# A change to a kernel

A Trainium2 kernel in raw Bass. Each change is traced through the code before it is run; then its result is given, and at the end why.

## The inputs

From the reference program:

~~~python
kernel_name = 'mk_gnn_resnorm_d1_gnn_r8_4009f9'
~~~

The reference program's inputs, by name, type and shape:

~~~text
x: float32 [12500, 128]
src: int32 [200000]
dst: int32 [200000]
L0_gnn_c1_wl: float32 [128, 128]
L0_gnn_c1_bl: float32 [128]
L0_gnn_c1_wr: float32 [128, 128]
L0_gnn_c1_br: float32 [128]
L0_gnn_c1_att: float32 [4, 32]
L0_gnn_c1_bias: float32 [128]
L0_gnn_c2_wl: float32 [128, 128]
L0_gnn_c2_bl: float32 [128]
L0_gnn_c2_wr: float32 [128, 128]
L0_gnn_c2_br: float32 [128]
L0_gnn_c2_att: float32 [4, 32]
L0_gnn_c2_bias: float32 [128]
L0_gnn_f1_w1: float32 [128, 512]
L0_gnn_f1_b1: float32 [512]
L0_gnn_f1_w2: float32 [512, 128]
L0_gnn_f1_b2: float32 [128]
L0_gnn_f2_w1: float32 [128, 512]
L0_gnn_f2_b1: float32 [512]
L0_gnn_f2_w2: float32 [512, 128]
L0_gnn_f2_b2: float32 [128]
L0_gnn_ln1_g: float32 [128]
L0_gnn_ln1_b: float32 [128]
L0_gnn_ln2_g: float32 [128]
L0_gnn_ln2_b: float32 [128]
~~~

## The kernel

This version passes the check below. Parts that the changes do not touch are left out, as marked.

~~~python
from contextlib import ExitStack
import concourse.bass as bass
from concourse import mybir
F32 = mybir.dt.float32
BF16 = mybir.dt.bfloat16
I32 = mybir.dt.int32
I16 = mybir.dt.int16
ALU = mybir.AluOpType
ACT = mybir.ActivationFunctionType
AX_X = mybir.AxisListType.X
DVE = mybir.EngineType.DVE
PE = mybir.EngineType.PE
P = 128
N = 12500
D = 128
H, C = 4, 32
F = 512
E = 200000
TILES = -(-N // P)
NP = TILES * P
CHUNKS = -(-E // P)
G = 16
# ... lines 23 to 25 left out
Q = 4
NQ = G // Q
W = D + H
RING = 3
BIG = 1.0e30
RESET = -1.0e38
EPS = 1e-5
SLOPE = 0.2
SLOT = G + 1
BT = 7
BATCHES = TILES // BT
FB = F // P
assert STEPS >= CHUNKS + TILES - 1 and GROUPS * G == STEPS and BATCHES * BT == TILES
def wait(eng, sem, value):
    if isinstance(value, int) and value <= 0:
        return
    eng.wait_ge(sem, value)
def hold(eng, sem, value, passed):
    wait(eng, sem, value)
    eng.sem_inc(passed, 1)
def build(nc, a, out):
    top = ExitStack()
    with top:
        def sb(name, shape, dt):
            return top.enter_context(nc.sbuf_tensor(name, shape, dt))
        def sem(name):
            return top.enter_context(nc.semaphore(name))
        xl_table = nc.dram_tensor("xl_table", [NP, D], F32).ap()
        flag_rows = nc.dram_tensor("flag_rows", [STEPS, 2 * P], BF16).ap()
        tile_of_step = nc.dram_tensor("tile_of_step", [SB, P], F32).ap()
        tile_offsets = nc.dram_tensor("tile_offsets", [2, STEPS + 1], I32).ap()
        m = {}
        m["xr3"] = sb("xr3", [P, TILES * 3 * D], BF16)
        m["sums"] = sb("sums", [P, TILES * W], F32)
        m["srcs"] = sb("srcs", [P, STEPS + 2 * G], I16)
        m["dloc"] = sb("dloc", [P, STEPS], BF16)
        m["resets"] = sb("resets", [P, STEPS], BF16)
        m["ident"] = sb("ident", [P, P], F32)
        m["ident16"] = sb("ident16", [P, P], BF16)
# ... lines 65 to 71 stand in the diff
        project_input(nc, a, m, xl_table)
        edges(nc, a, m, 1, xl_table, flag_rows, tile_offsets)
        dense(nc, a, m, 1, xl_table, None)
        edges(nc, a, m, 2, xl_table, flag_rows, tile_offsets)
        dense(nc, a, m, 2, None, out)
class Area:
    def __init__(self, work):
        self.work, self.at = work, 0
    def take(self, columns, dt=F32):
        size = {F32: 4, I32: 4, BF16: 2, I16: 2}[dt]
        words = -(-columns * size // 4)
        v = self.work[:, self.at:self.at + words]
        self.at += words
        assert self.at <= self.work.shape[1], self.at
        return v if dt == F32 else v.bitcast(dt)[:, 0:columns]
def prepare(nc, a, m, flag_rows, tile_of_step, tile_offsets):
    ctx = ExitStack()
    with ctx:
        def sem(name):
            return ctx.enter_context(nc.semaphore("p_" + name))
        area = Area(m["work"])
# ... lines 93 to 97 left out
        before = area.take(CHUNKS)
# ... lines 99 to 106 left out
        prep2 = area.at
        area2 = Area(m["work"])
        area2.at = prep2
# ... lines 110 to 118 left out
        loaded, iotas, stair = sem("loaded"), sem("iotas"), sem("stair")
        ident0, gathered, tiles_out, tiles_in = sem("ident0"), sem("gathered"), sem("tiles_out"), sem("tiles_in")
        turned, moved, rows_out, flags_out, v = sem("turned"), sem("moved"), sem("rows_out"), sem("flags_out"), sem("v")
        tables, tT, tC = sem("tables"), sem("tT"), sem("tC")
        block = ctx.enter_context(nc.Block())
        @block.sync
        def _(sp):
            sp.dma_start(last_dst, a["last_dst"].partition_broadcast(P)).then_inc(loaded, 16)
            sp.wait_ge(tC, 1)
            sp.dma_start(tile_of_step, tcol[0:SB, :]).then_inc(tiles_out, 16)
            sp.wait_ge(tiles_out, 16)
            sp.dma_start(tiles_b, tile_of_step.rearrange("k p -> (k p)").partition_broadcast(P)).then_inc(tiles_in, 16)
            sp.wait_ge(rows_out, 1)
            sp.dma_start(tile_offsets.rearrange("a b -> (a b)").partition_broadcast(1), trow[0:1, :]).then_inc(flags_out, 16)
            sp.wait_ge(tables, 1)
            sp.dma_start(flag_rows.rearrange("(k p) f -> p k f", p=P),
                         flags.rearrange("p (k f) -> p k f", k=SB)).then_inc(flags_out, 16)
            sp.wait_ge(flags_out, 32)
        @block.gpsimd
        def _(pool):
# ... lines 139 to 141 left out
            nc.gpsimd.memset(m["ident"][:, :], 0.0).then_inc(ident0, 1)
            pool.wait_ge(ident0, 1)
            nc.gpsimd.affine_select(out=m["ident"][:, :], in_=m["ident"][:, :], compare_op=ALU.not_equal,
                                    fill=1.0, base=0, pattern=[[-1, P]], channel_multiplier=1).then_inc(ident0, 1)
            pool.wait_ge(stair, 1)
            for k in range(SB):
                for rows, name in ((src_i, "src_chunks"), (dst_i, "dst_chunks")):
                    nc.gpsimd.indirect_dma_start(
                        out=rows[:, k * P:(k + 1) * P], out_offset=None, in_=a[name],
                        in_offset=bass.IndirectOffsetOnAxis(ap=chunk_idx[:, k:k + 1], axis=0)).then_inc(gathered, 16)
            pool.wait_ge(gathered, 32 * SB)
        @block.vector
        def _(dve):
            n = [0]
            def link(ins):
                n[0] += 1
                ins.then_inc(v, 1)
                dve.wait_ge(v, n[0])
            dve.wait_ge(ident0, 2)
            link(nc.vector.tensor_copy(m["ident16"][:, :], m["ident"][:, :]))
            dve.wait_ge(iotas, 3)
            link(nc.vector.tensor_copy(m["iota_row"][:, :], iota_i))
# ... lines 164 to 169 left out
            link(nc.vector.tensor_tensor(end_step, end_step, chunk_f, ALU.add))
            for k in range(SB):
                link(nc.vector.tensor_scalar(before, end_step, step_no[:, k:k + 1], None, ALU.is_lt))
                link(nc.vector.tensor_reduce(chunk_of[:, k:k + 1], before, axis=AX_X, op=ALU.add))
            link(nc.vector.tensor_tensor(tile_of, step_no, chunk_of, ALU.subtract))
            link(nc.vector.tensor_scalar(tile_of, tile_of, float(TILES - 1), None, ALU.min))
# ... lines 176 to 183 left out
            link(nc.vector.tensor_scalar(m["resets"][:, :], m["resets"][:, :], RESET, None, ALU.mult))
            link(nc.vector.memset(trow[0:1, :], 0))
            link(nc.vector.tensor_scalar(trow[0:1, 1:STEPS + 1], tiles_b[0:1, :], float(3 * D), None, ALU.mult))
            nc.vector.tensor_scalar(trow[0:1, STEPS + 2:2 * STEPS + 2], tiles_b[0:1, :], float(W), None,
# ... lines 188 to 191 left out
            for k in range(SB):
                c = slice(k * P, (k + 1) * P)
                link(nc.vector.tensor_scalar(dloc_f[:, c], dst_f[:, c], tile_base[:, k:k + 1], None, ALU.subtract))
# ... lines 195 to 200 left out
            nc.vector.tensor_scalar(f4[:, :, 0, :], f4[:, :, 0, :], RESET, None, ALU.mult).then_inc(tables, 1)
            nc.vector.tensor_copy(dloc_f[:, 0:1], dloc_f[:, 0:1]).then_inc(turned, 1)
            for k in range(SB):
                dve.wait_ge(moved, k + 1)
                c = slice(k * P, (k + 1) * P)
                link(nc.vector.tensor_copy(m["srcs"][:, c], ps[k % 2][:, 0:P]))
                nc.vector.tensor_copy(m["dloc"][:, c], ps[k % 2][:, P:2 * P]).then_inc(turned, 1)
        @block.tensor
        def _(pe):
            pe.wait_ge(ident0, 2)
            pe.wait_ge(stair, 1)
            nc.tensor.transpose(ps[0][0:SB, 0:P], tile_of, m["ident"][:, :]).then_inc(tT, 1)
            pe.wait_ge(tC, 1)
            for k in range(SB):
                pe.wait_ge(turned, max(1, k))
                c = slice(k * P, (k + 1) * P)
                nc.tensor.transpose(ps[k % 2][:, 0:P], src_f[:, c], m["ident"][:, :])
                nc.tensor.transpose(ps[k % 2][:, P:2 * P], dloc_f[:, c], m["ident"][:, :]).then_inc(moved, 1)
def load_projection(sp, a, m, layer, sem):
    c = f"c{layer}_"
    sp.dma_start(m["wproj"][:, 0:D], a[c + "wl"]).then_inc(sem, 16)
    sp.dma_start(m["wproj"][:, D:2 * D], a[c + "wr"]).then_inc(sem, 16)
# ... lines 223 to 229 stand in the diff
def project_input(nc, a, m, xl_table):
    ctx = ExitStack()
    with ctx:
        def sem(name):
            return ctx.enter_context(nc.semaphore("i_" + name))
        area = Area(m["work"])
        xT = [area.take(BT * P) for _ in range(2)]
        both = [area.take(BT * 2 * D) for _ in range(2)]
        ps = [ctx.enter_context(nc.psum_tensor(f"i_ps{i}", [P, 512], F32)) for i in range(2)]
        w_in, x_in, att0 = sem("w_in"), [sem("x_in0"), sem("x_in1")], sem("att0")
        made, added, hi, mid, rest1, low, stored, both_free = (
            sem(s) for s in ("made", "added", "hi", "mid", "rest1", "low", "stored", "both_free"))
        block = ctx.enter_context(nc.Block())
        x3 = parts_view(m)
        @block.sync
        def _(sp):
            sp.wait_ge(att0, 1)
            load_projection(sp, a, m, 1, w_in)
            with sp.Fori(0, BATCHES // 2) as it:
                for b in range(2):
                    k = it * 2 + b
                    sp.wait_ge(made, k * BT + BT)
                    sp.dma_start(xT[b], a["xT"][:, bass.ds(k * (BT * P), BT * P)]).then_inc(x_in[b], 16)
        @block.gpsimd
        def _(pool):
            nc.gpsimd.memset(m["att"][:, :], 0.0).then_inc(att0, 1)
            with pool.Fori(0, BATCHES // 2) as it:
                for b in range(2):
                    k = it * 2 + b
                    pool.wait_ge(added, k * BT + (BT + 2))
                    pool.dma_start(xl_table[bass.ds(k * (BT * P), BT * P), :].rearrange("(t p) d -> p t d", p=P),
# ... lines 261 to 264 left out
        def _(pe):
# ... lines 266 to 276 left out
        def _(dve):
# ... lines 278 to 280 left out
            with dve.Fori(0, BATCHES // 2) as it:
                for b in range(2):
                    k = it * 2 + b
                    b3 = both[b].rearrange("p (t d) -> p t d", t=BT)
                    for j in range(BT):
# ... lines 286 to 289 left out
                        nc.vector.tensor_tensor(b3[:, j, :], ps[(b * BT + j) % 2][:, 0:2 * D], m["bproj"][:, :],
                                                ALU.add).then_inc(added, 1)
                    rest = b3[:, :, D:2 * D]
                    tiles = bass.ds(k * BT, BT)
                    dve.wait_ge(hi, k + 1)
                    nc.vector.tensor_tensor(rest, rest, x3[:, tiles, 0, :], ALU.subtract).then_inc(rest1, 1)
                    dve.wait_ge(mid, k + 1)
                    nc.vector.tensor_tensor(x3[:, tiles, 2, :], rest, x3[:, tiles, 1, :], ALU.subtract).then_inc(low, 1)
        @block.scalar
        def _(act):
            with act.Fori(0, BATCHES // 2) as it:
                for b in range(2):
                    k = it * 2 + b
                    rest = both[b].rearrange("p (t d) -> p t d", t=BT)[:, :, D:2 * D]
                    tiles = bass.ds(k * BT, BT)
                    act.wait_ge(added, k * BT + (BT + 2))
                    nc.scalar.copy(x3[:, tiles, 0, :], rest).then_inc(hi, 1)
                    act.wait_ge(rest1, k + 1)
                    nc.scalar.copy(x3[:, tiles, 1, :], rest).then_inc(mid, 1)
def edges(nc, a, m, layer, xl_table, flag_rows, tile_offsets):
    ctx = ExitStack()
    with ctx:
        sems = []
        def sem(name):
            sems.append(nc.alloc_semaphore(f"e{layer}_{name}"))
            return sems[-1]
        def pb(name):
            return ctx.enter_context(nc.psum_tensor(f"e{layer}_{name}", [P, 512], F32))
        area = Area(m["work"])
        xg = [area.take(G * W).rearrange("p (s w) -> p s w", s=G) for _ in range(RING)]
        sel = [area.take(G * P, BF16).rearrange("p (s n) -> p s n", s=G) for _ in range(RING)]
        selT = [area.take(G * P, BF16).rearrange("p (s e) -> p s e", s=G) for _ in range(RING)]
        sel32 = area.take(G * P).rearrange("p (s n) -> p s n", s=G)
        flags = [area.take(2 * P, BF16) for _ in range(RING)]
# ... lines 324 to 333 stand in the diff
        absent = area.take(G)
        found = area.take(H * SLOT)
        upto = area.take(H * SLOT)
        upmax = area.take(H * SLOT)
        reset = area.take(H * SLOT + 1)
        rest = area.take(H * G)
        mx3 = area.take(G * 3 * H, BF16)
        mx = area.take(G * H)
        diff = area.take(G * H)
        grow = area.take(2 * H)
        z_ps = [pb("z0"), pb("z1")]
# ... lines 345 to 368 stand in the diff
        def over_groups(eng, body, head, tail):
            for g in range(head):
                body(g, g // RING, g % RING)
            loops = (tail - head) // RING
            with eng.Fori(0, loops) as it:
                for u in range(RING):
                    body(it * RING + (head + u), it + (head + u) // RING, (head + u) % RING)
            for g in range(head + loops * RING, tail):
                body(g, g // RING, g % RING)
        def over_iterations(eng, body):
            loops = (GROUPS - 3) // RING
            body(0, 0, 0, old=False)
            body(1, 0, 1)
            with eng.Fori(0, loops) as it:
                for u in range(RING):
                    body(it * RING + (2 + u), it + (2 + u) // RING, (2 + u) % RING)
            for g in range(2 + loops * RING, GROUPS):
                body(g, g // RING, g % RING, ahead=(g < GROUPS - 1))
            body(GROUPS, GROUPS // RING, GROUPS % RING, new=False, ahead=False)
        @block.sync
        def _(sp):
            def load(g, r, b):
                wait(sp, folded, g * FOLDS + (1 - 3) * FOLDS)
                for k in range(H + 1):
                    sp.dma_start(flags[b][k * G:(k + 1) * G, :],
                                 flag_rows[bass.ds(g * G, G), :]).then_inc(control[b], 16)
                sp.dma_start(offs[b][0:1, :].rearrange("p (w s) -> p w s", w=2),
                             tile_offsets[:, bass.ds(g * G, SLOT)].rearrange("(p w) s -> p w s", p=1)
                             ).then_inc(control[b], 16)
            over_groups(sp, load, 3, GROUPS)
        CONTROL = 16 * (H + 2)
        @block.gpsimd
        def _(pool):
            def gather(g, r, b):
                hold(pool, idx_ready, g + 1, passed)
                for s in range(G):
                    if s % Q == 0:
                        if not isinstance(g, int) or g >= RING:
                            hold(pool, summed, (g - RING) * (G // 2) + (s + Q) // 2, passed)
                    nc.gpsimd.indirect_dma_start(
                        out=xg[b][:, s, 0:D], out_offset=None, in_=xl_table,
                        in_offset=bass.IndirectOffsetOnAxis(ap=idx[b][:, s:s + 1], axis=0)
                    ).then_inc(gathered[b][s // Q], 16)
            over_groups(pool, gather, 3, GROUPS)
        @block.tensor
# ... lines 414 to 431 stand in the diff
                    zs = z_ps[q % 2][:, k * P:(k + 1) * P]
                    nc.tensor.matmul(zs, xg[b][:, s, 0:D], ident[:, :], is_transpose=True, start=True, stop=False)
                    for i in range(3):
                        last_i = nc.tensor.matmul(zs, m["xr3"][:, bass.ds(tiles[s % (G // 2)] + i * D, D)], selT[b][:, s, :],
                                                  start=False, stop=(i == 2))
                last_i.then_inc(z_summed, 1)
# ... lines 438 to 449 stand in the diff
                if p % 2 == 0:
                    pe.wait_ge(sel32_made, g * NQ + (p // 2 + 1))
                wait(pe, folded, g * FOLDS + (2 * p - 3) if p >= 3 else (g - 1) * FOLDS + (G - 3 + 2 * p))
                for s in (2 * p, 2 * p + 1):
                    i = nc.tensor.matmul(o_ps[(b * (G // 2) + p) % 3][:, (s % 2) * W:(s % 2 + 1) * W], sel32[:, s, :],
                                         xg[b][:, s, :], start=True, stop=True)
                i.then_inc(summed, 1)
            def load_tiles(g, r, b, half):
                hold(pe, control[b], r * CONTROL + CONTROL, passed)
                _, tiles = nc.values_load_multi_w_load_instructions(
                    offs[b][0:1, 1 + half * (G // 2):1 + (half + 1) * (G // 2)], engines=(PE,), min_val=0,
                    max_val=(TILES - 1) * 3 * D,
                    skip_runtime_bounds_check_because="the tile is held below TILES")
                return tiles
            def body(g, r, b, new=True, old=True, ahead=True):
                h, c = g - 1, (b + RING - 1) % RING
                g1, r1, b1 = g + 1, r + (b + 1) // RING, (b + 1) % RING
                if new:
# ... lines 468 to 481 stand in the diff
                    pe.wait_ge(last_split, h + 1)
                    for s in range(G):
                        cols = slice(s * 3 * (H + 1), (s + 1) * 3 * (H + 1))
                        i = nc.tensor.matmul(seen_ps[:, cols], sel[c][:, s, :], last3[:, cols],
                                             start=True, stop=True)
                    i.then_inc(found_made, 1)
# ... lines 488 to 493 stand in the diff
                        i = nc.tensor.matmul(mx_ps[:, s * 3 * H:(s + 1) * 3 * H], selT[c][:, s, :],
                                             mx3[:, s * 3 * H:(s + 1) * 3 * H], start=True, stop=True)
                    i.then_inc(mx_picked, 1)
# ... lines 497 to 533 stand in the diff
                wait(act, z_scored, n - 1)
                nc.scalar.activation(z[q % 2], z_ps[q % 2][:, :], ACT.Copy, scale=SLOPE).then_inc(z_scaled, 1)
            def widen_sel(g, b, q):
                wait(act, summed, (g - 1) * (G // 2) + 2 * (q + 1))
                nc.scalar.copy(sel32[:, q * Q:(q + 1) * Q, :], sel[b][:, q * Q:(q + 1) * Q, :]
                               ).then_inc(sel32_made, 1)
            def body(g, r, b, new=True, old=True, ahead=True):
                h, c = g - 1, (b + RING - 1) % RING
                g1, b1 = g + 1, (b + 1) % RING
# ... lines 543 to 552 stand in the diff
                    widen_sel(h, c, 0)
# ... lines 554 to 585 stand in the diff
            found3 = found.rearrange("p (h s) -> p h s", s=SLOT)
            upmax3 = upmax.rearrange("p (h s) -> p h s", s=SLOT)
# ... lines 588 to 602 stand in the diff
            def body(g, r, b, new=True, old=True, ahead=True):
                h, c = g - 1, (b + RING - 1) % RING
                done = [0]
                def mark(ins):
                    done[0] += 1
# ... lines 608 to 634 stand in the diff
                    link(nc.vector.tensor_scalar(absent, seen3[:, :, H], BIG, -BIG, ALU.mult, ALU.add))
                    link(nc.vector.tensor_tensor(found3[:, :, 1:SLOT],
                                                 seen3[:, :, 0:H].rearrange("p s h -> p h s"),
                                                 absent.unsqueeze(1).to_broadcast([P, H, G]), ALU.add))
# ... lines 639 to 667 stand in the diff
                    msg4 = carried[:, 0:D].rearrange("p (h c) -> p h c", h=H)
                    mark(nc.vector.tensor_tensor(msg4, msg4, grow[:, H:2 * H].unsqueeze(2).to_broadcast([P, H, C]),
                                                 ALU.mult))
                    nc.vector.tensor_tensor(carried[:, D:W], carried[:, D:W], grow[:, H:2 * H],
                                            ALU.mult).then_inc(folded, 1)
                    dve.wait_ge(weights, h + 1)
                def weight_messages(p):
                    x4 = xg[c][:, p * 2:p * 2 + 2, 0:D].rearrange("p s (h c) -> p s h c", h=H)
                    nc.vector.tensor_tensor(
                        x4, x4, xg[c][:, p * 2:p * 2 + 2, D:W].unsqueeze(3).to_broadcast([P, 2, H, C]),
                        ALU.mult).then_inc(messages, 1)
                def fold(s):
                    if s % 2 == 0:
                        dve.wait_ge(summed, h * (G // 2) + (s // 2 + 1))
                    dve.wait_ge(folded, h * FOLDS + (s + 1))
                    to = m["sums"][:, bass.ds(tiles[s + 1], W)]
                    nc.vector.tensor_tensor(to, to, o_ps[(c * (G // 2) + s // 2) % 3][:, (s % 2) * W:(s % 2 + 1) * W],
                                            ALU.add).then_inc(folded, 1)
                if old:
                    weight_messages(0)
                    weight_messages(1)
                    weight_messages(2)
                    settle()
# ... lines 691 to 703 stand in the diff
                assert not old or done[0] == CHAIN, done[0]
            nc.vector.memset(m["sums"][:, :], 0.0).then_inc(zeroed, 1)
# ... lines 706 to 713 stand in the diff
            over_iterations(dve, body)
    nc.clear_and_free_semaphores(sems)
    nc.all_engine_barrier()
def dense(nc, a, m, layer, xl_table, out):
    final = out is not None
    ctx = ExitStack()
    with ctx:
        def sem(name):
            return ctx.enter_context(nc.semaphore(f"d{layer}_{name}"))
        area = Area(m["work"])
        B = BT * P
        h = area.take(B)
        hT = area.take(B)
        u = area.take(FB * Q * P).rearrange("p (f n) -> p f n", f=FB)
        y = area.take(B)
        yT = area.take(B)
        xres = area.take(B)
        both = area.take(BT * 2 * D)
        w1 = area.take(F)
        w2 = area.take(F).rearrange("p (f d) -> p f d", f=FB)
        b1 = area.take(FB)
# ... lines 735 to 743 left out
        HALVES = ((0, Q), (Q, BT))
        names = ("weights_in", "x_in", "h_made", "h_turned", "hT_kept", "u_made", "u_kept", "y_made", "y_added",
                 "chain", "var_made", "dev_made", "normed", "y_turned", "yT_kept", "projected", "added",
                 "hi", "rest1", "mid", "low", "stored", "att0", "passed", "y_free")
        (weights_in, x_in, h_made, h_turned, hT_kept, u_made, u_kept, y_made, y_added, chain, var_made, dev_made,
         normed, y_turned, yT_kept, projected, added, hi, rest1, mid, low, stored, att0, passed, y_free) = (sem(s) for s in names)
        CHAIN = 3 + 3 + 4 + (3 if final else 0)
# ... lines 751 to 754 left out
        sums3 = m["sums"][:, :].rearrange("p (t w) -> p t w", w=W)
        f_, l_ = f"f{layer}_", f"ln{layer}_"
        def rows_of(dram, k):
            return dram[bass.ds(k * B, B), :].rearrange("(t p) d -> p t d", p=P)
        @block.sync
        def _(sp):
            sp.dma_start(w1, a[f_ + "w1"]).then_inc(weights_in, 16)
            sp.dma_start(w2, a[f_ + "w2"].rearrange("(f p) d -> p f d", p=P)).then_inc(weights_in, 16)
            sp.dma_start(b1, a[f_ + "b1"]).then_inc(weights_in, 16)
            for k, name in enumerate((f"c{layer}_bias", f_ + "b2", l_ + "g", l_ + "b")):
                sp.dma_start(rows[:, k, :], a[name].partition_broadcast(P)).then_inc(weights_in, 16)
            if not final:
                load_projection(sp, a, m, 2, weights_in)
            else:
                with sp.Fori(0, BATCHES) as k:
                    sp.wait_ge(h_made, k + 1)
                    sp.dma_start(xres.rearrange("p (t d) -> p t d", t=BT), rows_of(a["x"], k)).then_inc(x_in, 16)
        @block.gpsimd
        def _(pool):
# ... lines 774 to 784 left out
        def _(pe):
            ident = m["ident"][:, :]
            pe.wait_ge(weights_in, LOADS + (0 if final else 16 * (4 + H)))
            def turn(src, done):
                for n, (lo, hi_) in enumerate(HALVES):
                    for j in range(lo, hi_):
                        i = nc.tensor.transpose(turn_ps[n][:, (j - lo) * P:(j - lo + 1) * P],
                                                src[:, j * P:(j + 1) * P], ident)
                    i.then_inc(done, 1)
            with pe.Fori(0, BATCHES) as k:
                pe.wait_ge(h_made, k + 1)
                turn(h, h_turned)
                for n, (lo, hi_) in enumerate(HALVES):
# ... lines 798 to 805 left out
                    for j in range(lo, hi_):
                        at = slice((j - lo) * P, (j - lo + 1) * P)
                        for f in range(FB):
                            i = nc.tensor.matmul(y_ps[n][:, at], u[:, f, at], w2[:, f, :],
# ... lines 810 to 820 left out
        def _(act):
            act.wait_ge(weights_in, LOADS + (0 if final else 16 * (4 + H)))
            with act.Fori(0, BATCHES) as k:
                for n, (lo, hi_) in enumerate(HALVES):
                    act.wait_ge(h_turned, k * 2 + (n + 1))
                    nc.scalar.copy(hT[:, lo * P:hi_ * P], turn_ps[n][:, 0:(hi_ - lo) * P]).then_inc(hT_kept, 1)
                for n, (lo, hi_) in enumerate(HALVES):
                    if n:
                        act.wait_ge(y_made, k * 2 + 1)
                    for f in range(FB):
                        act.wait_ge(u_made, k * 2 * FB + (n * FB + f + 1))
                        nc.scalar.activation(u[:, f, 0:(hi_ - lo) * P], u_ps[f][:, 0:(hi_ - lo) * P], ACT.Relu,
                                             bias=b1[:, f:f + 1]).then_inc(u_kept, 1)
# ... lines 834 to 836 left out
                if not final:
                    for n, (lo, hi_) in enumerate(HALVES):
                        act.wait_ge(y_turned, k * 2 + (n + 1))
                        nc.scalar.copy(yT[:, lo * P:hi_ * P], turn_ps[n][:, 0:(hi_ - lo) * P]).then_inc(yT_kept, 1)
                    rest = both.rearrange("p (t d) -> p t d", t=BT)[:, :, D:2 * D]
                    tiles = bass.ds(k * BT, BT)
                    act.wait_ge(added, k * BT + BT)
                    nc.scalar.copy(x3[:, tiles, 0, :], rest).then_inc(hi, 1)
                    act.wait_ge(rest1, k + 1)
                    nc.scalar.copy(x3[:, tiles, 1, :], rest).then_inc(mid, 1)
        @block.vector
        def _(dve):
# ... lines 849 to 857 left out
            with dve.Fori(0, BATCHES) as k:
                done = [0]
                def link(ins):
                    done[0] += 1
                    ins.then_inc(chain, 1)
                    dve.wait_ge(chain, k * CHAIN + done[0])
                def normalize(r, affine):
# ... lines 865 to 867 left out
                    dve.sem_inc(passed, 1)
# ... lines 869 to 874 left out
                    for j in range(BT):
                        ins = nc.vector.tensor_scalar(y3[:, j, :], y3[:, j, :], norm3[:, j, 0:1], dev[:, j:j + 1],
                                                      ALU.subtract, ALU.mult)
                    if not affine:
                        ins.then_inc(normed, 1)
                    else:
                        link(ins)
                        link(nc.vector.tensor_tensor(y3, y3, all_tiles(2), ALU.mult))
                        nc.vector.tensor_tensor(y3, y3, all_tiles(3), ALU.add).then_inc(normed, 1)
                sums = sums3[:, bass.ds(k * BT, BT), :]
                den3 = den.rearrange("p (t h) -> p t h", h=H)
                link(nc.vector.tensor_scalar(den3, sums[:, :, D:W], 1e-16, None, ALU.add))
                link(nc.vector.reciprocal(den, den))
                link(nc.vector.tensor_tensor(
                    h.rearrange("p (t h c) -> p t h c", t=BT, h=H),
                    sums[:, :, 0:D].rearrange("p t (h c) -> p t h c", h=H),
                    den3.unsqueeze(3).to_broadcast([P, BT, H, C]), ALU.mult))
                nc.vector.tensor_tensor(h3, h3, all_tiles(0), ALU.add).then_inc(h_made, 1)
                if final:
                    dve.wait_ge(y_free, k + 1)
                for n, (lo, hi_) in enumerate(HALVES):
                    dve.wait_ge(y_made, k * 2 + (n + 1))
                    link(nc.vector.tensor_tensor(y[:, lo * P:hi_ * P], y_ps[n][:, 0:(hi_ - lo) * P],
                                                 h[:, lo * P:hi_ * P], ALU.add))
                link(nc.vector.tensor_tensor(y3, y3, all_tiles(1), ALU.add))
                normalize(0, True)
                if final:
                    dve.wait_ge(normed, k * NORMS + 1)
                    dve.wait_ge(x_in, k * 16 + 16)
                    link(nc.vector.tensor_tensor(y, y, xres, ALU.add))
                    normalize(1, False)
                else:
                    dve.wait_ge(projected, k + 1)
                    b3 = both.rearrange("p (t d) -> p t d", t=BT)
                    for j in range(BT):
                        nc.vector.tensor_tensor(b3[:, j, :], u_ps[j % FB][:, (j // FB) * 2 * D:(j // FB + 1) * 2 * D],
                                                m["bproj"][:, :], ALU.add).then_inc(added, 1)
                    rest = b3[:, :, D:2 * D]
                    tiles = bass.ds(k * BT, BT)
                    dve.wait_ge(hi, k + 1)
                    nc.vector.tensor_tensor(rest, rest, x3[:, tiles, 0, :], ALU.subtract).then_inc(rest1, 1)
                    dve.wait_ge(mid, k + 1)
                    nc.vector.tensor_tensor(x3[:, tiles, 2, :], rest, x3[:, tiles, 1, :], ALU.subtract).then_inc(low, 1)
                    dve.wait_ge(low, k + 1)
                    dve.wait_ge(stored, k * 16 + 16)
                assert done[0] == CHAIN, (done[0], CHAIN)
def kernel(**inputs):
# ... lines 922 to 933 left out
    for k, v in given.items():
        if k in ("x", "src", "dst"):
            continue
        if k.endswith("_att"):
            v = v.reshape(H * C, 1)
# ... lines 939 to 945 left out
    build(nc, a, out)
    r = run_bass_kernel_spmd(nc, [{"in_" + k: v for k, v in arrays.items()}], core_ids=[0])
    return r.results[0]["out"][:N]
~~~

## The check

Each version is built for the chip and then run in the instruction-level simulator with its race detector on. The run must end, and the outputs must be finite and agree with the reference within bounds. A version can fail by a data race, a semaphore race, a deadlock, NaN or inf, wrong values, a read of memory that it has not written, or a refusal by the build. The simulator fills memory that was never written with NaN and refuses most reads of bytes that still belong to an earlier tile.

## Change 1, to the kernel above

~~~diff
--- before.py
+++ after.py
@@ -65,7 +65,7 @@
         m["iota_row"] = sb("iota_row", [P, P], BF16)
         m["wproj"] = sb("wproj", [P, 2 * D], F32)
         m["bproj"] = sb("bproj", [P, 2 * D], F32)
-        m["att"] = sb("att", [P, H], F32)
+        m["att"] = sb("att", [P, G * H + G - 1], F32)
         WORK = 72384
         m["work"] = sb("work", [P, WORK // 4], F32)
         prepare(nc, a, m, flag_rows, tile_of_step, tile_offsets)
@@ -223,7 +223,8 @@
     sp.dma_start(m["bproj"][:, 0:D], a[c + "bl"].partition_broadcast(P)).then_inc(sem, 16)
     sp.dma_start(m["bproj"][:, D:2 * D], a[c + "br"].partition_broadcast(P)).then_inc(sem, 16)
     for h in range(H):
-        sp.dma_start(m["att"][h * C:(h + 1) * C, h:h + 1], a[c + "att"][h * C:(h + 1) * C, :]).then_inc(sem, 16)
+        sp.dma_start(m["att"][h * C:(h + 1) * C, (h + 1) * G - 1:(h + 1) * G],
+                     a[c + "att"][h * C:(h + 1) * C, :]).then_inc(sem, 16)
     return 16 * (4 + H)
 def parts_view(m):
     return m["xr3"][:, :].rearrange("p (t i d) -> p t i d", i=3, d=D)
@@ -324,10 +325,9 @@
         idx = [area.take(G, I32) for _ in range(RING)]
         offs = [area.take(2 * SLOT, I32) for _ in range(RING)]
         z = [area.take(Q * P) for _ in range(2)]
-        scores = area.take(G * H)
+        scores = area.take(P)
         running = area.take(P)
         last = area.take(P)
-        lastT = area.take(G * (H + 1))
         last3 = area.take(G * 3 * (H + 1), BF16)
         lrest = area.take(G * (H + 1))
         seen = area.take(G * (H + 1))
@@ -345,24 +345,22 @@
         t_ps = ctx.enter_context(nc.psum_tensor(f"e{layer}_t", [P, 1024], BF16))
         score_ps, small_ps = pb("scores"), pb("small")
         o_ps = [pb("o0"), pb("o1"), pb("o2")]
-        turned_ps = small_ps[:, 0:P]
-        lastT_ps = small_ps[:, P:P + G * (H + 1)]
-        at = P + G * (H + 1)
-        seen_ps = small_ps[:, at:at + G * 3 * (H + 1)]
-        mx_ps = small_ps[:, 0:G * 3 * H]
+        scoresT_ps = small_ps[:, 0:G * H]
+        lastT_ps = small_ps[:, G * H:G * (2 * H + 1)]
+        seen_ps = small_ps[:, G * (2 * H + 1):G * (2 * H + 1 + 3 * (H + 1))]
+        mx_ps = small_ps[:, G * H:G * 4 * H]
         gathered = [[sem(f"gathered{b}_{q}") for q in range(NQ)] for b in range(RING)]
         control = [sem(f"control{b}") for b in range(RING)]
         idx_ready = sem("idx_ready")
         sel_built, selT_turned, selT_made = sem("sel_built"), sem("selT_turned"), sem("selT_made")
         z_summed, z_scaled, z_rect, z_scored = sem("z_summed"), sem("z_scaled"), sem("z_rect"), sem("z_scored")
-        scores_kept, turned, last_made, last_turned, last_kept = (
-            sem("scores_kept"), sem("turned"), sem("last_made"), sem("last_turned"), sem("last_kept"))
-        last_high, last_split, sel32_made = sem("last_high"), sem("last_split"), sem("sel32_made")
+        scores_kept, last_made, last_turned = sem("scores_kept"), sem("last_made"), sem("last_turned")
+        last_split, sel32_made = sem("last_split"), sem("sel32_made")
         found_made, mx_made, mx_picked, chain = sem("found_made"), sem("mx_made"), sem("mx_picked"), sem("chain")
         grow_in, grown, diff_made, weights = sem("grow_in"), sem("grown"), sem("diff_made"), sem("weights")
         messages, summed, folded, zeroed = sem("messages"), sem("summed"), sem("folded"), sem("zeroed")
         passed = sem("passed")
-        CHAIN = 16
+        CHAIN = 17
         FOLDS = G + 1
         block = ctx.enter_context(nc.Block())
         r0 = m["resets"]
@@ -414,18 +412,18 @@
         def _(pe):
             ident = m["ident"]
             ident16 = m["ident16"]
-            def turn_sel(g, b, q):
-                n = g * NQ + q
-                pe.wait_ge(sel_built, 2 * n + 2)
+            def turn_sel(g, b, half):
+                n = g * 2 + half
+                pe.wait_ge(sel_built, g * G + (half + 1) * (G // 2))
                 wait(pe, selT_made, n)
-                for k in range(Q):
-                    i = nc.tensor.transpose(t_ps[:, k * P:(k + 1) * P], sel[b][:, q * Q + k, :],
+                for k in range(G // 2):
+                    i = nc.tensor.transpose(t_ps[:, k * P:(k + 1) * P], sel[b][:, half * (G // 2) + k, :],
                                             ident16[:, :])
                 i.then_inc(selT_turned, 1)
             def sum_z(g, r, b, q, tiles):
                 n = g * NQ + q
                 hold(pe, gathered[b][q], r * (16 * Q) + 16 * Q, passed)
-                pe.wait_ge(selT_made, n + 1)
+                pe.wait_ge(selT_made, g * 2 + (q // 2 + 1))
                 wait(pe, z_rect, n - 1)
                 for k in range(Q):
                     s = q * Q + k
@@ -438,12 +436,11 @@
             def score(g, q):
                 n = g * NQ + q
                 pe.wait_ge(z_rect, n + 1)
-                if q == 0:
-                    wait(pe, scores_kept, g)
                 for k in range(Q):
                     s = q * Q + k
-                    i = nc.tensor.matmul(score_ps[:, s:G * H:G], z[q % 2][:, k * P:(k + 1) * P], m["att"][:, :],
-                                         start=True, stop=True)
+                    i = nc.tensor.matmul(score_ps[0:G * H, 0:P],
+                                         m["att"][:, G - 1 - s:G - 1 - s + G * H], z[q % 2][:, k * P:(k + 1) * P],
+                                         start=(s == 0), stop=(s == G - 1))
                 i.then_inc(z_scored, 1)
             def weigh(g, b, p):
                 pe.wait_ge(messages, g * (G // 2) + (p + 1))
@@ -468,14 +465,12 @@
                     tiles = load_tiles(g, r, b, 1)
                 if old:
                     hold(pe, scores_kept, h + 1, passed)
-                    nc.tensor.transpose(turned_ps[0:G * H, :], scores, ident[:, :]).then_inc(turned, 1)
-                if new:
-                    score(g, 0)
-                if old:
+                    nc.tensor.transpose(scoresT_ps, scores[0:G * H, :], ident[0:G * H, 0:G * H])
                     pe.wait_ge(last_made, h + 1)
                     nc.tensor.transpose(lastT_ps, last[0:G * (H + 1), :], ident[0:G * (H + 1), 0:G * (H + 1)]
                                         ).then_inc(last_turned, 1)
                 if new:
+                    score(g, 0)
                     sum_z(g, r, b, 2, tiles)
                     score(g, 1)
                 if old:
@@ -488,6 +483,8 @@
                 if new:
                     sum_z(g, r, b, 3, tiles)
                     score(g, 2)
+                if ahead:
+                    turn_sel(g1, b1, 0)
                 if old:
                     pe.wait_ge(mx_made, h + 1)
                     for s in range(G):
@@ -497,37 +494,29 @@
                 if new:
                     score(g, 3)
                 if ahead:
+                    turn_sel(g1, b1, 1)
                     tiles = load_tiles(g1, r1, b1, 0)
                 for p in range(G // 2):
                     if old:
                         weigh(h, c, p)
-                    if ahead and p == 3:
-                        turn_sel(g1, b1, 0)
-                    if ahead and p == 4:
+                    if ahead and p == 2:
                         sum_z(g1, r1, b1, 0, tiles)
                     if ahead and p == 5:
-                        turn_sel(g1, b1, 1)
-                    if ahead and p == 6:
                         sum_z(g1, r1, b1, 1, tiles)
-                if ahead:
-                    turn_sel(g1, b1, 2)
-                    turn_sel(g1, b1, 3)
             tiles = load_tiles(0, 0, 0, 0)
-            for q in range(2):
-                turn_sel(0, 0, q)
+            turn_sel(0, 0, 0)
             for q in range(2):
                 sum_z(0, 0, 0, q, tiles)
-            for q in range(2, NQ):
-                turn_sel(0, 0, q)
+            turn_sel(0, 0, 1)
             over_iterations(pe, body)
         @block.scalar
         def _(act):
             def make_idx(g, b):
                 nc.scalar.copy(idx[b], m["srcs"][:, bass.ds(g * G, G)]).then_inc(idx_ready, 1)
-            def keep_selT(g, b, q):
-                act.wait_ge(selT_turned, g * NQ + (q + 1))
-                nc.scalar.copy(selT[b][:, q * Q:(q + 1) * Q, :],
-                               t_ps[:, 0:Q * P].rearrange("p (s e) -> p s e", s=Q)).then_inc(selT_made, 1)
+            def keep_selT(g, b, half):
+                act.wait_ge(selT_turned, g * 2 + (half + 1))
+                nc.scalar.copy(selT[b][:, half * (G // 2):(half + 1) * (G // 2), :],
+                               t_ps[:, :].rearrange("p (s e) -> p s e", e=P)).then_inc(selT_made, 1)
             def scale_z(g, q):
                 n = g * NQ + q
                 act.wait_ge(z_summed, n + 1)
@@ -543,10 +532,8 @@
                 if ahead:
                     make_idx(g + 2, (b + 2) % RING)
                 if old:
-                    act.wait_ge(last_turned, h + 1)
-                    nc.scalar.copy(last3.rearrange("p (s i h) -> p i h s", i=3, h=H + 1)[:, 0],
-                                   lastT_ps.rearrange("p (h s) -> p h s", s=G)).then_inc(last_high, 1)
-                    nc.scalar.copy(lastT, lastT_ps).then_inc(last_kept, 1)
+                    act.wait_ge(z_scored, h * NQ + NQ)
+                    nc.scalar.copy(scores[0:G * H, :], score_ps[0:G * H, 0:P]).then_inc(scores_kept, 1)
                 if new:
                     scale_z(g, 2)
                 if old:
@@ -554,32 +541,28 @@
                     widen_sel(h, c, 1)
                 if new:
                     scale_z(g, 3)
+                if ahead:
+                    keep_selT(g1, b1, 0)
                 if old:
                     act.wait_ge(grow_in, h + 1)
                     nc.scalar.activation(grow[:, H:2 * H], grow[:, 0:H], ACT.Exp).then_inc(grown, 1)
                     act.wait_ge(diff_made, h + 1)
                     nc.scalar.activation(xg[c][:, :, D:W], diff.rearrange("p (s h) -> p s h", h=H),
                                          ACT.Exp).then_inc(weights, 1)
+                if ahead:
+                    keep_selT(g1, b1, 1)
+                if old:
                     widen_sel(h, c, 2)
                     widen_sel(h, c, 3)
-                if new:
-                    act.wait_ge(z_scored, g * NQ + NQ)
-                    nc.scalar.copy(scores, score_ps[:, 0:G * H]).then_inc(scores_kept, 1)
                 if ahead:
-                    keep_selT(g1, b1, 0)
                     scale_z(g1, 0)
-                    keep_selT(g1, b1, 1)
                     scale_z(g1, 1)
-                    keep_selT(g1, b1, 2)
-                    keep_selT(g1, b1, 3)
             make_idx(0, 0)
             make_idx(1, 1)
-            for q in range(2):
-                keep_selT(0, 0, q)
+            keep_selT(0, 0, 0)
             for q in range(2):
                 scale_z(0, q)
-            for q in range(2, NQ):
-                keep_selT(0, 0, q)
+            keep_selT(0, 0, 1)
             over_iterations(act, body)
         @block.vector
         def _(dve):
@@ -588,15 +571,13 @@
             reset3 = reset[:, 0:H * SLOT].rearrange("p (h s) -> p h s", s=SLOT)
             seen3 = seen.rearrange("p (s h) -> p s h", h=H + 1)
             last4 = last3.rearrange("p (s i h) -> p i h s", i=3, h=H + 1)
-            lastT3 = lastT.rearrange("p (h s) -> p h s", s=G)
+            lastT3 = lastT_ps.rearrange("p (h s) -> p h s", s=G)
             lrest3 = lrest.rearrange("p (h s) -> p h s", s=G)
             mx4 = mx3.rearrange("p (s i h) -> p i h s", i=3, h=H)
             rest3 = rest.rearrange("p (h s) -> p h s", s=G)
-            def build_sel(g, b, p):
-                for k in range(2):
-                    i = nc.vector.tensor_scalar(sel[b][:, p * 2 + k, :], m["iota_row"][:, :],
-                                                m["dloc"][:, bass.ds(g * G + (p * 2 + k), 1)], None, ALU.is_equal)
-                i.then_inc(sel_built, 1)
+            def build_sel(g, b, s):
+                nc.vector.tensor_scalar(sel[b][:, s, :], m["iota_row"][:, :],
+                                        m["dloc"][:, bass.ds(g * G + s, 1)], None, ALU.is_equal).then_inc(sel_built, 1)
             def rectify(g, q):
                 dve.wait_ge(z_scaled, g * NQ + (q + 1))
                 nc.vector.tensor_tensor(z[q % 2], z_ps[q % 2][:, :], z[q % 2], ALU.max).then_inc(z_rect, 1)
@@ -608,27 +589,37 @@
                     ins.then_inc(chain, 1)
                 def settle():
                     dve.wait_ge(chain, h * CHAIN + done[0])
+                built = [0]
+                def build(count):
+                    for _ in range(count if ahead else 0):
+                        build_sel(g + 1, (b + 1) % RING, built[0])
+                        built[0] += 1
                 def link(ins):
                     mark(ins)
+                    build(min(1, G - built[0]))
                     settle()
                 if old:
                     mark(nc.vector.tensor_copy(
                         reset3[:, :, 1:SLOT],
                         r0[:, bass.ds(h * G, G)].unsqueeze(1).to_broadcast([P, H, G])))
                     dve.wait_ge(control[c], (r if c < b else r - 1) * CONTROL + CONTROL)
-                    dve.wait_ge(turned, h + 1)
+                    dve.wait_ge(z_scored, h * NQ + NQ)
                     link(nc.vector.tensor_tensor_scan(running[0:G * H, :], flags[c][0:G * H, 0:P],
-                                                      turned_ps[0:G * H, :], RESET, ALU.add, ALU.max))
+                                                      score_ps[0:G * H, 0:P], RESET, ALU.add, ALU.max))
                     nc.vector.tensor_tensor(last[0:G * (H + 1), :], running[0:G * (H + 1), :],
                                             flags[c][0:G * (H + 1), P:2 * P], ALU.mult).then_inc(last_made, 1)
-                    dve.wait_ge(last_high, h + 1)
-                    dve.wait_ge(last_kept, h + 1)
+                    build(3)
+                    dve.wait_ge(last_turned, h + 1)
+                    link(nc.vector.tensor_copy(last4[:, 0], lastT3))
                     link(nc.vector.tensor_tensor(lrest3, lastT3, last4[:, 0], ALU.subtract))
                     link(nc.vector.tensor_copy(last4[:, 1], lrest3))
                     nc.vector.tensor_tensor(last4[:, 2], lrest3, last4[:, 1], ALU.subtract).then_inc(last_split, 1)
+                else:
+                    build(G)
                 if new:
                     rectify(g, 2)
                 if old:
+                    build(1)
                     dve.wait_ge(found_made, h + 1)
                     link(nc.vector.tensor_reduce(
                         seen3, seen_ps.rearrange("p (s i h) -> p s h i", i=3, h=H + 1), axis=AX_X, op=ALU.add))
@@ -639,29 +630,31 @@
                     link(nc.vector.tensor_tensor_scan(upto, reset[:, 0:H * SLOT], found, RESET, ALU.add, ALU.max))
                     link(nc.vector.tensor_tensor_scan(upmax[:, ::-1], reset[:, 1:H * SLOT + 1][:, ::-1],
                                                       upto[:, ::-1], RESET, ALU.add, ALU.max))
+                    mark(nc.vector.tensor_copy(mx4[:, 0], upmax3[:, :, 1:SLOT]))
                     nc.vector.tensor_tensor(grow[:, 0:H], found3[:, :, 0], upmax3[:, :, 0],
                                             ALU.subtract).then_inc(grow_in, 1)
-                    link(nc.vector.tensor_copy(mx4[:, 0], upmax3[:, :, 1:SLOT]))
-                    mark(nc.vector.tensor_tensor(rest3, upmax3[:, :, 1:SLOT], mx4[:, 0], ALU.subtract))
                     settle()
+                    link(nc.vector.tensor_tensor(rest3, upmax3[:, :, 1:SLOT], mx4[:, 0], ALU.subtract))
                     link(nc.vector.tensor_copy(mx4[:, 1], rest3))
                     nc.vector.tensor_tensor(mx4[:, 2], rest3, mx4[:, 1], ALU.subtract).then_inc(mx_made, 1)
                     dve.wait_ge(grow_in, h + 1)
                     mark(nc.vector.tensor_copy(found3[:, :, 0], upmax3[:, :, G]))
+                if ahead:
+                    build(G - built[0])
                 if new:
                     rectify(g, 3)
                 if old:
+                    _, tiles = nc.values_load_multi_w_load_instructions(
+                        offs[c][0:1, SLOT:2 * SLOT], engines=(DVE,), min_val=0, max_val=(TILES - 1) * W,
+                        skip_runtime_bounds_check_because="the tile is held below TILES")
                     dve.wait_ge(mx_picked, h + 1)
                     link(nc.vector.tensor_reduce(
                         mx.rearrange("p (s h) -> p s h", h=H),
                         mx_ps.rearrange("p (s i h) -> p s h i", i=3, h=H), axis=AX_X, op=ALU.add))
                     link(nc.vector.tensor_tensor(
-                        diff.rearrange("p (s h) -> p s h", h=H), scores.rearrange("p (h s) -> p s h", h=H),
+                        diff.rearrange("p (s h) -> p s h", h=H), scoresT_ps.rearrange("p (h s) -> p s h", s=G),
                         mx.rearrange("p (s h) -> p s h", h=H), ALU.subtract))
                     nc.vector.tensor_scalar(diff, diff, 0.0, None, ALU.min).then_inc(diff_made, 1)
-                    _, tiles = nc.values_load_multi_w_load_instructions(
-                        offs[c][0:1, SLOT:2 * SLOT], engines=(DVE,), min_val=0, max_val=(TILES - 1) * W,
-                        skip_runtime_bounds_check_because="the tile is held below TILES")
                     dve.wait_ge(grown, h + 1)
                     wait(dve, folded, h * FOLDS)
                     carried = m["sums"][:, bass.ds(tiles[0], W)]
@@ -691,13 +684,10 @@
                 for p in range(G // 2):
                     if old:
                         fold(2 * p)
-                    if ahead:
-                        build_sel(g + 1, (b + 1) % RING, p)
-                    if old:
                         fold(2 * p + 1)
                         if p + 3 < G // 2:
                             weight_messages(p + 3)
-                    if ahead and p == 6:
+                    if ahead and p == 4:
                         rectify(g + 1, 0)
                 if ahead:
                     rectify(g + 1, 1)
@@ -706,8 +696,8 @@
             nc.vector.memset(found, -BIG).then_inc(zeroed, 1)
             nc.vector.memset(running, 1.0).then_inc(zeroed, 1)
             nc.vector.memset(reset, RESET).then_inc(zeroed, 1)
-            for p in range(G // 2):
-                build_sel(0, 0, p)
+            for s in range(G):
+                build_sel(0, 0, s)
             dve.wait_ge(zeroed, 4)
             rectify(0, 0)
             rectify(0, 1)
~~~

### Trace

1. Hunks in order.
- `att` grows from 4 to G*H+G-1 = 79 fp32 columns.
- `load_projection` puts head h in column 16h+15.
- Work area: `scores` becomes `[P, 128]`, `lastT` goes.
- PSUM views in `small_ps`: `scoresT_ps` 0:64, `lastT_ps` 64:144, `seen_ps` 144:384, `mx_ps` 64:256. Semaphores `turned`, `last_high`, `last_kept` go. CHAIN becomes 17.
- PE: `turn_sel` by halves, `score` accumulates into `score_ps[0:64, 0:128]`, the `turned_ps` transpose becomes a transpose to `scoresT_ps`, body reordered.
- ACT: `keep_selT` by halves, the `scores` copy moves into the next body, the lastT copies go.
- DVE: `build_sel` per step and spread through `link`, scan reads `score_ps`, lastT split reads PSUM, `diff` reads `scoresT_ps`, register loads move earlier.

2. Space. `work` 72384, `xr3` 98*3*128*2 = 75264, `sums` 98*132*4 = 51744. With STEPS = 1664 (inferred from 1563+97 = 1660 rounded to 16; its definition is left out) `srcs` 3392, `dloc` and `resets` 3328 each. Identities and `iota_row` 1024, projections 2048, `att` 316. The sum is 212828 bytes, against about 208 KiB. It fits narrowly; padding by the allocator is not shown. The edge work area loses 80 words and gains 64.

3. Does the sliding `att` window give the right rows? For s the stationary slice begins at column 15-s, so output row r sees column 15-s+r. Column 16h+15 falls on r = 16h+s. For s=0, h=3: row 48; for s=15, h=3: row 63, column 63 of 79. The other columns are zero through the Pool memset before `att0`. Every row is written by `start=(s == 0)` and the other fifteen add. The zero region is `score_ps`'s own bank, so no other group clears it.

4. Is `score_ps` overwritten too early? `score(g, 0)` now follows `hold(pe, scores_kept, h + 1, passed)` and `pe.wait_ge(last_made, h + 1)`. The second comes after the scan's `link`. Both readers are finished.

5. Are the two readers of `score_ps` ordered with each other? ACT: `act.wait_ge(z_scored, h * NQ + NQ)` then `nc.scalar.copy(scores[0:G * H, :], score_ps[0:G * H, 0:P])`. DVE: `dve.wait_ge(z_scored, h * NQ + NQ)` then the scan of the same `score_ps[0:G * H, 0:P]`. For h=0 both are released by z_scored = 4. Nothing orders them. The Trainium skill's PSUM page says that ScalarE and VectorE reading one bank and quadrant at once collide, reads against reads included. Whether the simulator's detector counts two reads is not shown. This stays open as a possible data race.

6. `small_ps` reuse. The scoresT transpose of h follows the previous body's `weigh`, whose `messages` come after that body's `diff`. `seen_ps` is written after `last_split`, so after DVE's two reads of `lastT_ps`. `mx_ps` overlaps lastT and seen and follows `mx_made`. `scoresT_ps` columns 0:64 are untouched until `diff`; a later start clears bits, not data.

7. Selection counts. `sel_built` is one per step: `turn_sel(g1, b1, 0)` needs 16(g+1)+8. DVE builds 1 at the scan, 3 after `last_made`, 3 at the lastT links, 1 before `found_made`: 8. Links after that give 9 to 15, and `build(G - built[0])` completes 16 before `rectify(g, 3)`. In body 0 `build(G)` gives all 16. Does `sel[b1]` still have a reader, group g-2? The previous body's last fold waited for all eight `summed`, which need `sel32_made` from every widening, so no.

8. Deadlock? PE `score(g, 2)` needs z_rect 4g+3, which DVE gives before `found_made`. `score(g, 3)` needs `rectify(g, 3)`, which needs `scale_z(3)`; ACT runs it before `keep_selT(g1, 0)`. `turn_sel(g1, 1)` needs selT_made 2g+3, one after that copy. `rectify(g + 1, 0)` at p=4 needs `sum_z` issued after weigh 2, whose messages are already out. No cycle appears; prologue counts 1 and 2 match as well.

9. Does moving the z_scored wait on ACT free `idx` early? `make_idx(g + 2, ...)` overwrites the slot of g-1. ACT's `scale_z(g-1, 3)` waited on z_summed, and PE held all four gathered quarters first. Closed there.

10. CHAIN: resets 1, scan 2, lastT split 3 to 5, seen 6, absent 7, found 8, upto 9, upmax 10, high part 11, rest 12, mid 13, found carry 14, mx 15, diff 16, msg 17. It agrees with 17.

11. Are the operands of the `diff` subtraction alike? Output: `diff.rearrange("p (s h) -> p s h", h=H)` is [128, 16, 4]. Second input `mx.rearrange("p (s h) -> p s h", h=H)` is [128, 16, 4]. First input `scoresT_ps.rearrange("p (h s) -> p s h", s=G)` starts from columns laid out as [128, 4, 16]. The removed line had `scores.rearrange("p (h s) -> p s h", h=H)`, giving [128, 16, 4]. If the view keeps that order, the axes are no longer turned.

12. What does that do? Shapes (4,16) and (16,4) do not match and do not broadcast, so an operand shape check, if the builder makes one, refuses the instruction while it is being traced. If only element counts were compared, position 1 would be step 0, head 1 in `mx` and step 1, head 0 in the scores. The attention weights would then mix heads and edges, finite because of the `min` with 0 and the exponent. No later line repairs it. The other h-s views, `lastT3` against `last4[:, 0]`, are both [128, 5, 16] and agree.

13. `diff` has one PSUM input and one SBUF input, and the scan likewise, which is legal for VectorE. The two 8-block copies of `t_ps` are 1024 bf16, one bank.

14. Ranking: the mismatched shape in `diff` is present on every schedule and is met at build time, before any run. Next come wrong values if the builder lets it through, and the unordered pair of reads on `score_ps`. The forecast is a refusal by the build, with wrong values as the main alternative.

Verdict before the run: the build refuses it (chance of passing: 5 in 100).

### Result

The version failed with a data race.

~~~text
PsumBankConflict: PSUM bank conflict (core 0): DVE READ(e1_scores) and the earlier Activation READ(e1_scores) both use PSUM bank 3, partitions 0-31, and nothing orders them: the earlier instruction is Activation instruction #43 and engine DVE is only synchronized with Activation instructions through #41.
Prior Instruction I-5540 : ACT TensorCopy wait:S[e1_z_scored]>=4 out=[dt.float32@work_set+16086:[[18096, 64], [1, 128]]] in=[dt.float32@e1_scores_set:[[512, 64], [1, 128]]]  update:S[e1_scores_kept]++1
Current Instruction I-5941 : DVE TensorScalarPtr wait:S[e1_z_scored]>=4 out=[dt.float32@work_set+16214:[[18096, 64], [1, 128]]] in=[dt.bfloat16@work_set+29056:[[36192, 64], [1, 128]], -100000000000000000000000000000000000000, dt.float32@e1_scores_set:[[512, 64], [1, 128]]] op0=AluOpType.add reverse0=False op1=AluOpType.max reverse1=False apply_transpose=False is_tensor_scalar_addr=False is_scalar_tensor_tensor=True is_tensor_tensor_scan=True negate_second_output=False  update:S[e1_chain]++1
~~~

## Trying a fix

Step 5 found it: Activation #43 is I-5540, the `scores` copy; I-5941 is the DVE scan. Both wait only for `z_scored` >= 4 and read bank 3, while DVE knows Activation through #41. A DVE wait for `scores_kept`, which I-5540 raises, supplies the order.

~~~diff
--- before.py
+++ after.py
@@ -604,5 +604,5 @@
                         r0[:, bass.ds(h * G, G)].unsqueeze(1).to_broadcast([P, H, G])))
                     dve.wait_ge(control[c], (r if c < b else r - 1) * CONTROL + CONTROL)
-                    dve.wait_ge(z_scored, h * NQ + NQ)
+                    dve.wait_ge(scores_kept, h + 1)
                     link(nc.vector.tensor_tensor_scan(running[0:G * H, :], flags[c][0:G * H, 0:P],
                                                       score_ps[0:G * H, 0:P], RESET, ALU.add, ALU.max))
~~~

The copy follows all score matmuls of h and gives `scores_kept` h+1, so the scan comes after both. The copy needs nothing from this scan, so no cycle arises. The next increment needs `score(g, 0)`, held behind `last_made`, hence after the DVE wait. No space or chain count changes. The remaining risk is a fault hidden behind the first, in the `small_ps` or `t_ps` reuse or in the values of `diff`. Chance of passing: 84 in 100.

The patched version passed the check.

The run confirms that the wait for `scores_kept` cures the fault in the check: the scan starts only after the copy of the same h has finished. No line of the change is undone. What is given up is the overlap of these two reads, which share a bank and must not overlap. The space total and CHAIN are as before. The patched version was not run on a chip.

## Why change 1 failed

The rule that decides the case is on the Trainium skill's PSUM page: VectorE and ScalarE must not use one bank and 32-partition quadrant at the same time, and two reads count.

In the original kernel ACT's copy was the only reader of `score_ps`. The scan read `turned_ps`, in the bank of `small_ps`, after a PE transpose that itself waited for `scores_kept`, and `diff` read `scores` in SBUF.

A chip would be harmed too where the reads overlap: that page measures ScalarE-read with VectorE-read raising `PSUM_COLLISION`, with wrong data for the readers. This kernel on a chip is not run.

The trace in hindsight. The forecast of the trace, a refusal by the build, was wrong. Step 5 had the exact pair and the value 4, then left it open: "Whether the simulator's detector counts two reads is not shown." The page cited there counts reads against reads, and the check has a race detector. With nothing between the two waits on `z_scored`, the step should have ended in a finding.

The refusal that steps 12 and 14 drew from step 11 is refuted: the build accepted the `diff` subtraction, since the message comes from a run. The alternative in step 12, weights that mix heads and edges, did not come either: the patched version leaves that subtraction as it is, and its values agree with the reference within the bounds. This also speaks against the end of step 11, that the axes are no longer turned. Step 14 called the mismatch present on every schedule and placed it above a hazard already traced.

Recounted, the CHAIN of 17 and the selection counts of steps 7 and 8 hold. The space total of 212828 bytes holds with the inferred STEPS of 1664, whose definition is left out.

To carry over. When a change gives one PSUM bank and 32-partition quadrant a second engine, even one that only reads, look for semaphores that order the two engines' accesses. A shared wait on the producer releases both at once and orders neither.
